# A change to a kernel

A Trainium2 kernel in raw Bass. Each change is traced through the code before it is run; then its result is given, and at the end why.

## The inputs

The reference program's inputs, by name, type and shape:

~~~text
x: float32 [1, 256, 512]
ctx_1024: float32 [1, 25088, 512]
L0_xattn_Wq: float32 [128, 512]
L0_xattn_bq: float32 [128]
L0_xattn_Wk: float32 [128, 512]
L0_xattn_bk: float32 [128]
L0_xattn_Wv: float32 [512, 512]
L0_xattn_bv: float32 [512]
L0_attn_W_kv_down: float32 [512, 128]
L0_attn_W_k_up: float32 [128, 512]
L0_attn_W_v_up: float32 [128, 512]
L0_attn_W_q: float32 [512, 512]
L0_attn_W_q_rope: float32 [512, 32]
L0_attn_W_k_rope: float32 [128, 32]
L0_attn_W_o: float32 [512, 512]
L0_ffn_gate_w: float32 [8, 512]
L0_ffn_wg: float32 [8, 512, 128]
L0_ffn_wu: float32 [8, 512, 128]
L0_ffn_wd: float32 [8, 128, 512]
~~~

## The kernel

This version passes the check below. Parts that the changes do not touch are left out, as marked.

~~~python
from contextlib import ExitStack
import concourse.bass as bass
from concourse import mybir
ALU = mybir.AluOpType
ACT = mybir.ActivationFunctionType
F32 = mybir.dt.float32
F32R = mybir.dt.float32r
BF16 = mybir.dt.bfloat16
U32 = mybir.dt.uint32
AX_X = mybir.AxisListType.X
P = 128
T = 256
D = 512
TILE = 2048
EPS = 1e-5
class Queues:
    def __init__(self, nc, ctx):
        self.nc, self.ctx = nc, ctx
        self.lists = {e: [] for e in ("sync", "scalar", "vector", "gpsimd", "tensor")}
        self.sems, self.count, self.seen = {}, {}, {}
    def put(self, eng, fn, waits=(), sig=None, inc=1):
        for m in waits:
            sem, value = m
            if self.seen.get((eng, sem), 0) < value:
                self.seen[(eng, sem)] = value
                self.lists[eng].append(("wait", self.sems[sem], value))
        if sig is None:
            self.lists[eng].append(("do", fn, None, 0))
            return None
        if sig not in self.sems:
            self.sems[sig] = self.ctx.enter_context(self.nc.semaphore("s_" + sig))
            self.count[sig] = 0
        self.count[sig] += inc
        self.lists[eng].append(("do", fn, self.sems[sig], inc))
        return sig, self.count[sig]
    def dma(self, eng, dst, src, sig, waits=()):
        return self.put(eng, lambda e: e.dma_start(dst, src), waits, sig, 16)
    def play(self, eng, e):
        for item in self.lists[eng]:
            if item[0] == "wait":
                e.wait_ge(item[1], item[2])
            else:
                ins = item[1](e)
                if item[2] is not None:
                    ins.then_inc(item[2], item[3])
def program(nc, x, ctxn, ctxt, wkt, wqt, wvt, bqk, bv, kvd, kup, vup, wq, qrope, krope, wo, gate, wg, wu, wd,
            cossin, ident, mask, iota, out):
    NB = ctxn.shape[0] // D
    SC = 1.0 / float(P) ** 0.5
    with ExitStack() as ctx:
        q = Queues(nc, ctx)
        put, dma = q.put, q.dma
        def sb(name, shape, dt=F32):
            return ctx.enter_context(nc.sbuf_tensor(name, shape, dt))
        def several(name, n, shape, dt=F32):
            with ExitStack() as group:
                return [group.enter_context(nc.sbuf_tensor(f"{name}{i}", shape, dt)) for i in range(n)]
        def once(name, shape, dt=F32):
            with nc.sbuf_tensor(name, shape, dt) as t:
                return t
        ps = [ctx.enter_context(nc.psum_tensor(f"ps{i}", [P, 1024], F32)) for i in range(4)]
        def bank(i):
            return ps[i // 2][:, 512 * (i % 2):512 * (i % 2) + 512]
        bqk_s = sb("bqk_s", [P, 2])
        id_s = sb("id_s", [P, P])
        x_s = sb("x_s", [P, 2, D])
        h_s = sb("h_s", [P, 2, D])
        yTh = once("yTh", [P, 4, T], F32R)
        hT = sb("hT", [P, 4, T])
# ... lines 70 to 85 left out
        kvd_s = sb("kvd_s", [P, 4, P])
# ... lines 87 to 105 left out
        def sm(name, shape, dt=F32):
            return stream.enter_context(nc.sbuf_tensor(name, shape, dt))
        rawt = sm("rawt", [P, TILE])
        rawn = sm("rawn", [P, TILE])
        th = sm("th", [P, TILE], F32R)
        tl = sm("tl", [P, TILE], F32R)
# ... lines 112 to 118 left out
        wkh = sm("wkh", [P, 512], F32R)
        wkl = sm("wkl", [P, 512], F32R)
# ... lines 121 to 127 left out
        wq_s = proj.enter_context(nc.sbuf_tensor("wq_s", [P, 4, D], F32))
# ... lines 129 to 140 left out
        def sa(name, shape, dt=F32):
            return att.enter_context(nc.sbuf_tensor(name, shape, dt))
        ckv = sa("ckv", [P, T])
        v_s = sa("v_s", [P, 2, D])
        qa = sa("qa", [P, 8, T])
        ka = sa("ka", [P, 8, T])
        rtx = ExitStack()
        rt = rtx.enter_context(nc.sbuf_tensor("rt", [32, 6, T], F32))
# ... lines 149 to 158 left out
        DX = [dma("sync", x_s[:, r, :], xr[:, r, :], f"dx{r}") for r in range(2)]
        DWK = dma("scalar", wk_s[:], wkt, "dwk")
        DID = dma("scalar", id_s[:], ident, "did")
        wq0 = zf
        DBK = dma("scalar", bqk_s[:], bqk, "dbk")
        ctn = ctxn.rearrange("(b p j) d -> b p (j d)", p=P, j=4)
        HALF = (slice(0, TILE // 2), slice(TILE // 2, TILE))
        n_rd, t_rd, n_ld, t_ld = {}, {}, {}, {}
        wst = h_s[:].rearrange("p a b -> p (a b)")
        def raw_t(b):
            return raw1 if b == 1 else rawt
        def load_t(b, k):
            old = [] if b < 2 else t_rd[0, k] if b == 2 else t_rd[b - 1, k]
            t_ld[b, k] = dma("sync", raw_t(b)[:, HALF[k]], ctxt[b][:, HALF[k]], f"dt{k}{'b' if b == 1 else ''}", old)
        KW = {}
        def raw_n(b, k):
            return wst if (b, k) == (1, 1) else rawn[:, HALF[k]]
        def load_n(b, k):
            old = [] if b == 0 else hm if (b, k) == (1, 1) else n_rd[0, 1] if (b, k) == (2, 1) else n_rd[b - 1, k]
            n_ld[b, k] = dma("sync", raw_n(b, k), ctn[b][:, HALF[k]], "dn1b" if (b, k) == (1, 1) else f"dn{k}", old)
        for k in range(2):
            load_t(0, k)
        DWQ = dma("sync", wq0[:, 0:512], wqt, "dwq")
        for k in range(2):
            load_t(1, k)
        for k in range(2):
            load_n(0, k)
        Th, Tl, Nh, Nl, KP, KPH, KPL, S, ZF, ZH, ZL, AV, ZA = ({} for _ in range(13))
        def split_t(b, k):
            n = HALF[k]
            free = [] if b == 0 else [KW[0], Tl[0, k]] if b == 1 else [KP[b - 1]]
            Th[b, k] = put("scalar", lambda e: e.activation(th[:, n], raw_t(b)[:, n], ACT.Copy), [t_ld[b, k], *free], "th")
            return lambda: split_tl(b, k)
        def split_tl(b, k):
            n = HALF[k]
            Tl[b, k] = put("vector", lambda e: e.tensor_tensor(tl[:, n], raw_t(b)[:, n], th[:, n], ALU.subtract),
                           [t_ld[b, k], Th[b, k]] + ([KP[0]] if b == 1 else []), "tl")
            t_rd[b, k] = [Th[b, k], Tl[b, k]]
            if b == 0:
                load_t(2, k)
            elif 2 <= b < NB - 1:
                load_t(b + 1, k)
        def split_n(b, k, later=False):
            n, s_ = HALF[k], b % 2
            av = [AV[b - 2]] if b >= 2 else [m for k_ in range(2) for m in t_rd[1, k_]] if b else []
            Nh[b, k] = put("scalar", lambda e: e.activation(nh[s_][:, n], raw_n(b, k), ACT.Copy), [n_ld[b, k]] + av, "nh")
            def low():
                Nl[b, k] = put("vector", lambda e: e.tensor_tensor(nl[s_][:, n], raw_n(b, k), nh[s_][:, n], ALU.subtract),
                               [n_ld[b, k], Nh[b, k]] + av, "nl")
                n_rd[b, k] = [Nh[b, k], Nl[b, k]]
                if (b, k) == (0, 1):
                    load_n(2, 1)
                elif b + 1 < NB and (b, k) != (1, 1):
                    load_n(b + 1, k)
            return low if later else low()
        WZ = put("gpsimd", lambda e: e.memset(wz[:], 0.0), (), "wz")
        for k in range(14):
            put("tensor", lambda e: e.matmul(bank(7), wz[:, 0:P], wz[:], start=True, stop=True), [WZ])
        Z0 = put("gpsimd", lambda e: e.memset(zacc[:], 0.0), (), "pz")
        ONE = put("gpsimd", lambda e: e.memset(one_s[:], 1.0), (), "pz")
        SQ0 = put("vector", lambda e: e.memset(sq[:], 1.0), (), "sq0")
        WARM = [put("scalar", lambda e: e.activation(sq[0:1, 1:2], sq[0:1, 0:1], ACT.Sqrt), [SQ0], "lnw")]
        WKH = put("scalar", lambda e: e.activation(wkh[:], wk_s[:], ACT.Copy), [DWK], "wkh")
        def stat(k, n=2):
            return st[:, k:k + n]
# ... lines 224 to 233 left out
        m = put("vector", lambda e: e.reciprocal(stat(26), stat(24)), [m], "ln")
        def first_keys(w, t, c, wait, opens=False, mark=None):
            n = slice(512 * c, 512 * c + 512)
            return put("tensor", lambda e: e.matmul(bank(0), w[:, c * P:(c + 1) * P], t[:, n], start=opens,
                                                    stop=mark == "kp"), wait, mark)
        def first_rows(r):
            h = put("vector", lambda e: e.tensor_scalar(h_s[:, r, :], x_s[:, r, :], mv[:, r, 0:1], stat(26 + r, 1),
                                                        ALU.subtract, ALU.mult), [m], "lnh")
            for k in range(4):
                f = put("tensor", lambda e, k=k: e.transpose(bank(6 + r)[:, k * P:(k + 1) * P],
                                                             h_s[:, r, k * P:(k + 1) * P], id_s[:]),
                        [h, DID], "lnt" if k == 3 else None)
            return f
        low_t = [split_t(0, k) for k in range(2)]
        hm = [first_rows(0)]
        for c in range(2):
            first_keys(wkh, th, c, [WKH, Th[0, 0]], opens=c == 0)
        hm.append(first_rows(1))
        WK = put("vector", lambda e: e.tensor_tensor(wkl[:], wk_s[:], wkh[:], ALU.subtract), [WKH], "wkl")
        for c in range(2):
            first_keys(wkl, th, c, [WK])
        load_n(1, 1)
        tp = [bank(6 + r).rearrange("p (c n) -> p c n", c=4) for r in range(2)]
        hm = [put("scalar", lambda e: e.activation(hT[:, :, 0:P], tp[0], ACT.Copy, scale=2.0), [hm[0]], "lne_a"),
              put("vector", lambda e: e.tensor_scalar(hT[:, :, P:T], tp[1], 2.0, None, ALU.mult), [hm[1]], "lne_v")]
        put("scalar", lambda e: e.activation(sq[0:1, 6:7], sq[0:1, 0:1], ACT.Sigmoid), [SQ0], "sgw")
        for low in low_t:
            low()
        for c in range(4):
            QP_PE = put("tensor", lambda e, c=c: e.matmul(bank(6)[:, 0:T], wq0[:, c * P:(c + 1) * P], hT[:, c, :],
                                                          start=(c == 0), stop=(c == 3)), hm + [DWQ], "qp" if c == 3 else None)
        for c in range(2, 4):
            first_keys(wkh, th, c, [Th[0, 1]])
        for c in range(2, 4):
            KW[0] = first_keys(wkl, th, c, [], mark="kw" if c == 3 else None)
        for c in range(4):
            KP[0] = first_keys(wkh, tl, c, [Tl[0, c // 2]], mark="kp" if c == 3 else None)
        def keys(b, steps=range(3)):
            passes = [(wkh, th), (wkl, th), (wkh, tl)]
            for i in steps:
                w, t = passes[i]
                for c in range(4):
                    tH, tL = Th[b, c // 2], Tl[b, c // 2]
                    wait = [WKH, tH] + [KPL[k] for k in (b - 2,) if k in KPL] if i == 0 else \
                        [WK] if i == 1 else [tL]
                    KP[b] = put("tensor", lambda e, w=w, t=t, c=c, i=i: e.matmul(
                        bank(b % 2), w[:, c * P:(c + 1) * P], t[:, c * 512:(c + 1) * 512],
                        start=(i == 0 and c == 0), stop=(i == 2 and c == 3)), wait, "kp" if (i, c) == (2, 3) else None)
        def key_parts(b):
            KPH[b] = put("scalar", lambda e: e.activation(kph[:], bank(b % 2), ACT.Identity, bias=bqk_s[:, 1:2]),
                         [KP[b], DBK] + ([S[b - 1]] if b else []), "kph")
            KPL[b] = put("vector", lambda e: e.scalar_tensor_tensor(
                out=kpl[:], in0=bank(b % 2), scalar=bqk_s[:, 1:2], in1=kph[:],
                op0=ALU.add, op1=ALU.subtract), [KPH[b]], "kpl")
        def scores(b):
            turns = [(j, i) for j in range(4) for i in range(3)] if b else [(j, i) for i in range(3) for j in range(4)]
            for j, i in turns:
                o = bank(2 + j // 2)[:, T * (j % 2):T * (j % 2) + T]
                js = slice(j * P, (j + 1) * P)
                k, w = [(kph, qph), (kph, qpl), (kpl, qph)][i]
                wait = [[KPH[b], QPH], [QP], [KPL[b]]][i] + [ZF[k] for k in (b - 1,) if k in ZF]
                m = put("tensor", lambda e, o=o, js=js, k=k, w=w, i=i, j=j: e.matmul(
                    o, k[:, js], w[:], start=(i == 0 and j % 2 == 0), stop=(i == 2 and j % 2 == 1)), wait,
                    "s" if (i == 2 and j % 2) else None)
                if (i, j % 2) == (2, 1):
                    S[b, j // 2] = m
            S[b] = m
        def weights(b):
            for g in range(2):
                gs = slice(512 * g, 512 * g + 512)
                m = put("scalar", lambda e, g=g, gs=gs: e.activation(zf[:, gs], bank(2 + g), ACT.Sigmoid, scale=SC),
                        [S[b, g]] + ([ZL[b - 1], ZA[b - 1]] if b else [QP_PE]), "zf")
            ZF[b] = m
            av = [AV[b - 2]] if b >= 2 else []
            ZH[b] = put("scalar", lambda e: e.activation(zh[b % 2][:], zf[:], ACT.Copy), [ZF[b]] + av, "zh")
            ZL[b] = put("vector", lambda e: e.tensor_tensor(zl[b % 2][:], zf[:], zh[b % 2][:], ALU.subtract), [ZH[b]] + av, "zl")
        def weight_sum(b):
            ZA[b] = put("vector", lambda e: e.tensor_tensor(zacc[:], zacc[:], zf[:], ALU.add),
                        [ZF[b], Z0] + ([ZA[b - 1]] if b else []), "za")
        def values(b, js=range(4), rs=(0, 1), sig="av"):
            n_h, n_l = nh[b % 2], nl[b % 2]
            two = [(j, r) for j in (0, 1) for r in rs]
            passes = [(zh[b % 2], n_h), (zl[b % 2], n_h), (zh[b % 2], n_l)]
            if b == 0:
                turns = [(j, r, i) for i in (0, 2, 1) for j, r in two] + [(j, r, i) for j in (2, 3) for r in rs for i in range(3)]
            elif len(rs) == 1 and js[0] == 0:
                turns = [(j, rs[0], i) for i in (0, 2, 1) for j in js[:2]] + [(j, rs[0], i) for j in js[2:] for i in range(3)]
            else:
                turns = []
                for j in js:
                    turns += [(j, r, i) for i in (0, 2, 1) for r in rs] if j == 0 else \
                        [(j, r, i) for r in rs for i in range(3)]
            for j, r, i in turns:
                z, n = passes[i]
                nH, nL = Nh[b, j // 2], Nl[b, j // 2]
                wait = {0: [ZH[b], nH], 1: [ZL[b]], 2: [nL]}[i]
                AV[b] = put("tensor", lambda e, z=z, n=n, i=i, j=j, r=r: e.matmul(
                    bank(4 + r), z[:, j * T + r * P:j * T + r * P + P], n[:, j * D:(j + 1) * D],
                    start=(b == 0 and i == 0 and j == 0), stop=(b == NB - 1 and i == 2 and j == 3)),
                    wait, sig if (j, r, i) == (3, rs[-1], 2) else None)
            return AV[b]
        low_t = [split_t(1, 0)]
        QPH = put("scalar", lambda e: e.activation(qph[:], bank(6)[:, 0:T], ACT.Identity, bias=bqk_s[:, 0:1]),
                  [QP_PE, DBK], "qph")
        QP = put("vector", lambda e: e.scalar_tensor_tensor(
            out=qpl[:], in0=bank(6)[:, 0:T], scalar=bqk_s[:, 0:1], in1=qph[:], op0=ALU.add, op1=ALU.subtract),
            [QPH], "qpl")
        key_parts(0)
        low_t.append(split_t(1, 1))
        for low in low_t:
            low()
        split_n(0, 0)
        late = [(kvd_s[:], kvd), (qr_s[:], qrope), (kr_s[:], krope), (kup_s[:], kup),
                (vup_s[:], vup), (gate_s[:], gate), (cs_s[:], cossin), (mk_s[:], mask), (io_s[:], iota), (bv_s[:], bv)]
        def flat(t):
            return t.rearrange("p a b -> p (a b)")
        ups = [tuple(flat(t[:, 2 * k:2 * k + 2]) for t in (wvt, wvh, wvl)) for k in range(2)]
        ups += [tuple(flat(t[:, c]) for t in m) for m in ((wg, wgh, wgl), (wu, wuh, wul)) for c in range(4)]
        UP, DUP = [], []
        def up_load(i):
            DUP.append(dma("sync", wst, ups[i][0], "dup", UP[-1:]))
        def up_split(i):
            _, hi, lo = ups[i]
            m = put("scalar", lambda e: e.activation(hi, wst, ACT.Copy), DUP[-1:], "uph")
            UP.append(put("vector", lambda e: e.tensor_tensor(lo, wst, hi, ALU.subtract), [m], "upl"))
        for b in range(NB):
            if b < NB - 1:
                scores(b)
                weights(b)
                keys(b + 1)
                if b == 0:
                    split_n(0, 1)
                weight_sum(b)
                key_parts(b + 1)
                for k in range(2):
                    if b + 2 < NB:
                        split_t(b + 2, k)()
                for k in range(2):
                    split_n(b + 1, k)
                if b >= 2 and late:
                    LATE = dma("sync", *late.pop(0), "dlate")
                elif b >= 16 and b % 2 and len(UP) < len(ups):
                    up_split(len(UP))
                if b >= 15 and b % 2 and len(DUP) < len(ups):
                    up_load(len(DUP))
                if b == NB - 3:
                    DWQ2 = dma("sync", wq_s[:], wq, "dwq2", t_rd[NB - 1, 0] + t_rd[NB - 1, 1] + [n_ld[NB - 1, 1]])
                if b == NB - 2:
                    DWO = dma("sync", wo_s[:], wo, "dwo", n_rd[NB - 1, 0] + n_rd[NB - 1, 1])
                    DWD = [dma("sync", wds[k][:], wd[:, 2 * k:2 * k + 2, :].rearrange("p a b -> p (a b)"), f"dwd{k}",
                               [KP[NB - 1]]) for k in range(2)]
            if b < NB - 2:
                values(b)
        last = NB - 1
        values(last - 1, rs=(0,))
        scores(last)
        weights(last)
        weight_sum(last)
        ZS = put("vector", lambda e: e.tensor_reduce(zsum[:], zacc[:].rearrange("p (j n) -> p n j", j=4), AX_X, ALU.add),
                 [ZA[last]], "zs")
        values(last - 1, (0, 1, 2), (1,))
        DONE = [values(last, rs=(0,), sig="av0")]
        values(last - 1, (3,), (1,))
        x1, y_s, yT = x_s, h_s, hT
        def half(r):
            return slice(r * P, r * P + P)
        def transposes(src, r, bk, wait, sig):
            for k in range(4):
                m = put("tensor", lambda e, k=k: e.transpose(bank(bk)[:, k * P:(k + 1) * P],
                                                             src[:, r, k * P:(k + 1) * P], id_s[:]),
                        wait, sig if k == 3 else None)
            return m
        def chunks(bk):
            return bank(bk).rearrange("p (c n) -> p c n", c=4)
        def table(fn):
            put("scalar", lambda e: e.activation(sq[0:1, 1:2], sq[0:1, 0:1], fn), [SQ0], None)
        def sum_out(r):
            return put("scalar", lambda e: e.activation(y_s[:, r, :], bank(4 + r), ACT.Copy), [DONE[r]], "ya")
        def sum_turned(r, bk, mark):
            hi = put("scalar", lambda e: e.activation(yTh[:, :, half(r)], chunks(bk), ACT.Copy), [mark], "yt_e")
            lo = put("vector", lambda e: e.tensor_tensor(yTl[:, :, half(r)], chunks(bk), yTh[:, :, half(r)], ALU.subtract),
                     [hi, ZS], "yt_l")
            return hi, lo
        def project_v(r, bk, wait):
            hi, lo = YT[r]
            for i, (t, w, mark) in enumerate(((yTh, wvh, hi), (yTh, wvl, hi), (yTl, wvh, lo))):
                for c in range(4):
                    m = put("tensor", lambda e, t=t, w=w, c=c, i=i: e.matmul(
                        bank(bk), t[:, c, half(r)], w[:, c, :], start=(i == 0 and c == 0), stop=(i == 2 and c == 3)),
                        [mark, UP[1], *wait], "xp" if (i, c) == (2, 3) else None)
            return m
        def split_o(k):
            n = slice(2 * k, 2 * k + 2)
            hi = put("scalar", lambda e: e.activation(flat(woh[:, n]), flat(wo_s[:, n]), ACT.Copy), [DWO], "woh")
            return lambda: put("vector", lambda e: e.tensor_tensor(flat(wol[:, n]), flat(wo_s[:, n]), flat(woh[:, n]),
                                                                   ALU.subtract), [hi], "wol")
        def col(r, k, n=1):
            return st[:, 32 * r + k:32 * r + k + n]
        def norm_stats(r, bk, wait):
            X = put("vector", lambda e: e.tensor_tensor(x1[:, r, :], bank(bk), x1[:, r, :], ALU.add), wait, "x1")
            m = put("vector", lambda e: e.bn_stats(col(r, 0, 6), x1[:, r, :]), [X], "ln")
            m = put("vector", lambda e: e.bn_aggr(col(r, 8, 2), col(r, 0, 6)), [m], "ln")
            m = put("vector", lambda e: e.tensor_scalar(col(r, 12), col(r, 9), EPS, None, ALU.add), [m], "ln")
            return X, put("scalar", lambda e: e.activation(col(r, 14), col(r, 12), ACT.Sqrt), [m], "lnq")
        def norm_rows(r, mark):
            m = put("vector", lambda e: e.reciprocal(col(r, 16), col(r, 14)), [mark], "ln")
            m = put("vector", lambda e: e.scalar_tensor_tensor(
                out=col(r, 18), in0=col(r, 12), scalar=col(r, 16), in1=col(r, 14), op0=ALU.mult, op1=ALU.add), [m], "ln")
            m = put("vector", lambda e: e.reciprocal(col(r, 20), col(r, 18)), [m], "ln")
            return put("vector", lambda e: e.tensor_scalar(h_s[:, r, :], x1[:, r, :], col(r, 8), col(r, 20),
                                                           ALU.subtract, ALU.mult), [m], "lnh")
        table(ACT.Sqrt)
        YA = sum_out(0)
        m = transposes(y_s, 0, 6, [YA], "yt")
        YT = [sum_turned(0, 6, m)]
        values(last, (0,), (1,))
        for r in range(2):
            m = put("tensor", lambda e, r=r: e.matmul(bank(0)[:, r:r + 1], zsum[:, half(r)], one_s[:],
                                                      start=True, stop=True), [ZS, ONE, KPL[last]], "zs1" if r else None)
        XM = [project_v(0, 2, [ZF[last]])]
        low_o = [split_o(k) for k in range(2)]
        ZR = put("vector", lambda e: e.tensor_copy(zcol[:], bank(0)[:, 0:2]), [m], "zr")
        for r in range(2):
            XB = put("vector", lambda e, r=r: e.scalar_tensor_tensor(
                out=x_s[:, r, :], in0=bv_s[:], scalar=zcol[:, r:r + 1], in1=x_s[:, r, :], op0=ALU.mult, op1=ALU.add),
                [ZR, LATE], "xb")
        low_o[0]()
        DONE.append(values(last, (1, 2, 3), (1,), sig="av1"))
        X1, RS = [None, None], [None, None]
        X1[0], RS[0] = norm_stats(0, 2, [XM[0], XB])
        YB = [put("scalar", lambda e, w=w: e.activation(y_s[:, 1, w], bank(5)[:, w], ACT.Copy), [DONE[1]], "ya")
              for w in (slice(0, T), slice(T, D))]
        HN = [norm_rows(0, RS[0])]
        for k in range(4):
            m = put("tensor", lambda e, k=k: e.transpose(bank(7)[:, k * P:(k + 1) * P], y_s[:, 1, k * P:(k + 1) * P],
                                                         id_s[:]), [YB[k // 2]], "yt" if k == 3 else None)
        n = transposes(h_s, 0, 0, [HN[0], ZR], "lnt")
        YT.append(sum_turned(1, 7, m))
        HT = [put("vector", lambda e: e.tensor_scalar(hT[:, :, half(0)], chunks(0), 2.0, None, ALU.mult), [n], "lne_v")]
        WOL = low_o[1]()
        XM.append(project_v(1, 3, []))
        def project(psum, weights_of, rows, wait, sig):
            for c in range(4):
                m = put("tensor", lambda e, c=c: e.matmul(psum, weights_of(c), hT[:, c, rows], start=(c == 0),
                                                          stop=(c == 3)), wait, sig if c == 3 else None)
            return m
        CKV, QR, KR, KT, VT = ({} for _ in range(5))
        def latents(r, b_c, b_q, b_k, b_v, wait):
            n = half(r)
            m = project(bank(b_c)[:, 0:P], lambda c: kvd_s[:, c, :], n, [HT[r], *wait], "ck")
            CKV[r] = put("scalar", lambda e: e.activation(ckv[:, n], bank(b_c)[:, 0:P], ACT.Copy), [m], "ckv")
            QR[r] = project(bank(b_q)[:, 0:P], lambda c: qr_s[:, c, :], n, [X1[r], YT[1][0]], "qr")
            KR[r] = put("tensor", lambda e: e.matmul(bank(b_c)[:, 0:P], kr_s[:], ckv[:, n], start=True, stop=True),
                        [CKV[r]], "kr")
            for t in range(4):
                KT[r] = put("tensor", lambda e, t=t: e.matmul(bank(b_k)[:, P * t:P * t + P], kup_s[:, P * t:P * t + P],
                                                              ckv[:, n], start=(t == 0), stop=(t == 3)), [X1[r]],
                            "k" if t == 3 else None)
            values_up(r, b_v, 0)
        def values_up(r, b_v, k):
            w = slice(T * k, T * k + T)
            VT[r] = put("tensor", lambda e: e.matmul(bank(b_v)[:, w], ckv[:, half(r)], vup_s[:, w], start=k == 0, stop=k == 1),
                        [], "v" if k else None)
        ROT, KA, QA, VE = {}, {}, {}, {}
        def turned(which, r, bk, mark):
            n, k = half(r), 3 * which
            put("vector", lambda e: e.tensor_tensor(rt[:, k, n], bank(bk)[0:32, 0:P], cs_s[0:32, n], ALU.mult), [mark], "rt")
            m = put("vector", lambda e: e.tensor_tensor(rt[:, k + 1, n], bank(bk)[32:64, 0:P], cs_s[32:64, n], ALU.mult),
                    [], "rt")
            return put("vector", lambda e: e.tensor_tensor(rt[:, k + 2, n], rt[:, k, n], rt[:, k + 1, n], ALU.add), [m], "rt")
        def spread(which, r, dst, mark):
            n, k = half(r), 3 * which
            for u in range(2):
                ROT[which, r] = put("vector", lambda e, u=u: e.tensor_copy(
                    dst[64 * u + 32:64 * u + 64, :, n], rt[:, k + 2:k + 3, n].to_broadcast([32, 8, P])), [mark], "ro")
        def k_copies(r, bk):
            src = bank(bk).rearrange("p (t n) -> p t n", t=4)
            for i in range(4):
                KA[r] = put("scalar", lambda e, i=i: e.activation(
                    ka[64 * (i % 2):64 * (i % 2) + 32, i // 2::2, half(r)], src[32 * i:32 * i + 32], ACT.Copy), [KT[r]], "ka")
        def q_copies(g, mark, src, slots):
            done = []
            for i in range(4):
                d, b = qa[64 * (i % 2):64 * (i % 2) + 32, slots(i), :], src[32 * i:32 * i + 32]
                if i % 2:
                    done.append(put("vector", lambda e, b=b, d=d: e.tensor_copy(d, b), [mark], "qav"))
                else:
                    done.append(put("scalar", lambda e, b=b, d=d: e.activation(d, b, ACT.Copy), [mark], "qaa"))
            QA[g] = done
        def query(t, o, wait):
            return project(o, lambda c: wq_s[:, c, P * t:P * t + P], slice(0, T), wait, "q")
        latents(0, 1, 2, 4, 6, [])
        X1[1], RS[1] = norm_stats(1, 3, [XM[1]])
        k_copies(0, 4)
        HN.append(norm_rows(1, RS[1]))
        m = transposes(h_s, 1, 0, [HN[1], HT[0]], "lnt")
        values_up(0, 6, 1)
        VE[0] = put("scalar", lambda e: e.activation(v_s[:, 0, :], bank(6), ACT.Copy), [VT[0]], "ve_a")
        HT.append(put("vector", lambda e: e.tensor_scalar(hT[:, :, half(1)], chunks(0), 2.0, None, ALU.mult), [m], "lne_v"))
        f = turned(0, 0, 2, QR[0])
        spread(0, 0, qa, f)
        latents(1, 5, 7, 3, 0, [YB[1]])
        values_up(1, 0, 1)
        table(ACT.Exp)
        KT0 = turned(1, 0, 1, KR[0])
        spread(1, 0, ka, KT0)
        k_copies(1, 3)
        query(0, bank(1)[:, 0:T], [KT0, HT[1], DWQ2])
        QT = query(1, bank(1)[:, T:2 * T], [])
        spread(0, 1, qa, turned(0, 1, 7, QR[1]))
        f = turned(1, 1, 5, KR[1])
        q_copies(0, QT, bank(1).rearrange("p (t n) -> p t n", t=2), lambda i: slice(i // 2, 4, 2))
        spread(1, 1, ka, f)
        QT = query(2, bank(2)[:, 0:T], [ROT[0, 0]])
        VE[1] = put("scalar", lambda e: e.activation(v_s[:, 1, :], bank(0), ACT.Copy), [VT[1]], "ve_a")
        units = [(0, list(range(8))), (1, list(range(4))), (0, list(range(8, 16)))] + \
            [(1, list(range(4 * k, 4 * k + 4))) for k in range(1, 4)]
        NU = len(units)
        SB, TB = ((4, 6), (5, 7)), (0, 3)
        SS, NM, EX, TR, WT, PV, AE, RR = ({} for _ in range(8))
        def sbank(p, u):
            return bank(SB[p % 2][u])
        def a_scores(p):
            qt, heads = units[p]
            n = P * (qt + 1)
            wait = [*QA[heads[-1] // 8], *ROT.values(), KA[0], KA[1], VE[0]] if p else \
                [*QA[0], ROT[0, 0], ROT[1, 0], KA[0], VE[0]]
            for i, h in enumerate(heads):
                u, k = h % 2, i // 2
                rows = slice(64 * u, 64 * u + 64)
                put("tensor", lambda e, h=h, u=u, k=k, rows=rows, i=i: e.matmul(
                    sbank(p, u)[:, n * k:n * k + n], qa[rows, h // 2, half(qt)], ka[rows, h // 2, 0:n],
                    start=(i < 2), stop=False), wait + ([EX[p - 2, u]] if p >= 2 else []))
            c = 512 // n
            for u in range(2):
                o = sbank(p, u).rearrange("p (c n) -> p c n", c=c)[:, :, n - P:n]
                SS[p, u] = put("tensor", lambda e, o=o: e.matmul(
                    o, mk_s[:, 1, :], mk_s[:, 0:1, :].to_broadcast([P, c, P]), start=False, stop=True), [], "ss")
        def a_max(p, u):
            qt, heads = units[p]
            c, k = 4 // (qt + 1), 2 * p + u
            v = sbank(p, u).rearrange("p (c n) -> p c n", c=c)
            m = put("vector", lambda e: e.tensor_reduce(sm_s[:, k, 0:c], v, AX_X, ALU.max), [SS[p, u]], "mx")
            NM[p, u] = put("vector", lambda e: e.tensor_scalar(sm_s[:, k, 4:4 + c], sm_s[:, k, 0:c], -0.125, None,
                                                               ALU.mult), [m], "mx")
        def a_exp(p, u):
            qt, heads = units[p]
            n, k, w = P * (qt + 1), 2 * p + u, w_s[2 * (p % 2) + u]
            for c in range(512 // n):
                h = heads[u + 2 * c]
                EX[p, u] = put("scalar", lambda e, c=c, h=h: e.activation(
                    w[:, n * c:n * c + n], sbank(p, u)[:, n * c:n * c + n], ACT.Exp,
                    bias=sm_s[:, k, 4 + c:5 + c], scale=0.125, accum_out=esum[:, qt, h:h + 1]),
                    [NM[p, u]] + ([TR[p - 2, u]] if p >= 2 else []), "ex")
        def a_trans(p, u):
            for c in range(4):
                TR[p, u] = put("tensor", lambda e, c=c: e.transpose(
                    bank(TB[u])[:, c * P:c * P + P], w_s[2 * (p % 2) + u][:, c * P:c * P + P], id_s[:]),
                    [EX[p, u]] + ([WT[p - 1, u]] if p else [VE[1], KA[1]]) + ([RR[0]] if p == 4 else []),
                    "tr" if c == 3 else None)
        def a_evac(p, u, eng):
            wait = [TR[p, u]] + ([PV[p - 2]] if p >= 2 else [])
            dst = wT[2 * (p % 2) + u]
            if eng == "scalar":
                WT[p, u] = put("scalar", lambda e: e.activation(dst[:], bank(TB[u]), ACT.Copy), wait, "wta")
            else:
                WT[p, u] = put("vector", lambda e: e.tensor_copy(dst[:], bank(TB[u])), wait, "wtv")
        def a_pv(p):
            qt, heads = units[p]
# ... lines 603 to 613 left out
        def a_sums(qt):
            m = put("vector", lambda e: e.reciprocal(einv[:, qt, :], esum[:, qt, :]),
                    [EX[p, u] for p in range(NU) if units[p][0] == qt for u in range(2)], "rc")
            return put("vector", lambda e: e.tensor_copy(
                eexp, einv[:, qt, :].rearrange("p (h o) -> p h o", o=1).to_broadcast([P, 16, 32])),
                [m] + ([RR[0]] if qt else []), "rc")
        def a_spread(qt, bk, wait):
            for t in range(4):
                f = put("tensor", lambda e, t=t: e.matmul(
                    bank(bk)[:, P * t:P * t + P], eexp[:, 4 * t:4 * t + 4, :].rearrange("p h o -> p (h o)"), id_s[:],
                    start=(t == 0), stop=(t == 3)), wait, "rr" if t == 3 else None)
            return f
        def a_spread_out(qt, bk, mark):
            RR[qt] = put("scalar", lambda e: e.activation(rr, bank(bk), ACT.Copy), [mark] + ([AE[0]] if qt else []), "rr_s")
        AH, AL = {}, {}
        def a_norm(qt):
            src = bank(1 + qt).rearrange("p (t n) -> p t n", t=4)
            r4 = rr[:].rearrange("p (t n) -> p t n", t=4)
            n = half(qt)
            done = [RR[qt]] + [PV[p] for p in range(NU) if units[p][0] == qt]
            AH[qt] = put("vector", lambda e: e.tensor_tensor(aTh[:, :, n], src, r4, ALU.mult), done, "ah")
            def rest():
                AE[qt] = put("vector", lambda e: e.tensor_tensor(aT[:, :, n], src, r4, ALU.mult), [], "ae")
                AL[qt] = put("vector", lambda e: e.tensor_tensor(aTl[:, :, n], aT[:, :, n], aTh[:, :, n], ALU.subtract),
                             [AE[qt]], "al")
            return rest
        def project_o(r, bk, wait):
            n = half(r)
            for i, (t, w, mark) in enumerate(((aTh, woh, AH[r]), (aTh, wol, AH[r]), (aTl, woh, AL[r]))):
                for c in range(4):
                    m = put("tensor", lambda e, t=t, w=w, c=c, i=i: e.matmul(
                        bank(bk), t[:, c, n], w[:, c, :], start=(i == 0 and c == 0), stop=(i == 2 and c == 3)),
                        [mark, WOL, *wait],
                        "wo" if (i, c) == (2, 3) else None)
            return m
        def turns(p):
            a_trans(p, 0)
            a_trans(p, 1)
        def maxima(p):
            a_max(p, 0)
            a_max(p, 1)
        def exps(p):
            a_exp(p, 0)
            a_exp(p, 1)
        a_scores(0)
        maxima(0)
        q_copies(1, QT, bank(2)[:, 0:T], lambda i: 4 + i // 2)
        QT = query(3, bank(1)[:, 0:T], QA[0])
        exps(0)
        q_copies(1, QT, bank(1)[:, 0:T], lambda i: 6 + i // 2)
        a_scores(1)
        maxima(1)
        turns(0)
        a_evac(0, 0, "scalar")
        a_evac(0, 1, "vector")
        exps(1)
        a_scores(2)
        maxima(2)
        a_pv(0)
        turns(1)
        a_evac(1, 0, "vector")
        a_evac(1, 1, "vector")
        exps(2)
        a_scores(3)
        maxima(3)
        turns(2)
        a_evac(2, 0, "scalar")
        a_evac(2, 1, "vector")
# ... lines 682 to 685 left out
        maxima(4)
        turns(3)
        a_evac(3, 0, "scalar")
        a_evac(3, 1, "vector")
# ... lines 690 to 702 left out
        XO = [project_o(0, 6, [EX[4, 1]])]
# ... lines 704 to 712 left out
        HN[0] = norm_rows(0, RS[0])
        a_pv(5)
        a_norm(1)()
        HP, LG, OH = {}, {}, {}
        def norm_turn(r, bk, wait):
            return transposes(h_s, r, bk, [HN[r], *wait], "lnt")
        def norm_parts(r, bk, m):
            n, t = half(r), chunks(bk)
            hi = put("scalar", lambda e: e.activation(hTh[:, :, n], t, ACT.Copy, scale=2.0), [m], "lne_h")
            lo = put("vector", lambda e: e.scalar_tensor_tensor(
                out=hTl[:, :, n], in0=t, scalar=2.0, in1=hTh[:, :, n], op0=ALU.mult, op1=ALU.subtract), [hi], "lne_l")
            full = put("scalar", lambda e: e.activation(hT[:, :, n], t, ACT.Copy, scale=2.0), [lo], "lne_a")
            HP[r] = [lo, full]
        def logits(r, bk, wait):
            for c in range(4):
                m = put("tensor", lambda e, c=c: e.matmul(bank(bk)[:, 0:8], hT[:, c, half(r)], gate_s[:, c, :],
                                                          start=(c == 0), stop=(c == 3)), [*HP[r], *wait],
                        "lg" if c == 3 else None)
            LG[r] = put("vector", lambda e: e.tensor_copy(lg[:, r, :], bank(bk)[:, 0:8]), [m], "gt")
            a = put("vector", lambda e: e.max(mx[:, r, :], lg[:, r, :]), [LG[r]], "gt")
            a = put("vector", lambda e: e.max_index(ix[:, r, :], mx[:, r, :], lg[:, r, :]), [a], "gt")
            a = put("vector", lambda e: e.tensor_copy(ixf[:, r:r + 1], ix[:, r, 0:1]), [a], "gt")
            OH[r] = put("vector", lambda e: e.tensor_scalar(oh[:, r, :], io_s[:], ixf[:, r:r + 1], None, ALU.is_equal),
                        [a], "gt")
        GU, GM, SQR, IT, TI, ITH, ITL, WD = ({} for _ in range(8))
        UB, IB = ((5, 7), (4, 0)), (3, 6)
        def experts_up(r, k, j, wait):
            wh, wl = ((wgh, wgl), (wuh, wul))[j]
            n = 0
            for c in range(4):
                for w, h in ((wh, hTh), (wl, hTh), (wh, hTl)):
                    n += 1
                    GU[r, k, j] = put("tensor", lambda e, w=w, h=h, c=c, n=n: e.matmul(
                        bank(UB[k][j]), h[:, c, half(r)], w[:, c, 4 * k:4 * k + 4, :].rearrange("p a b -> p (a b)"),
                        start=(n == 1), stop=(n == 12)), [HP[r][0], UP[-1], *wait], "gu" if n == 12 else None)
        def square(r, k):
            mask = oh[:, r, 4 * k:4 * k + 4].rearrange("p (e o) -> p e o", o=1).to_broadcast([P, 4, P])
            old = [IT[r - 1, k]] if r else []
            GM[r, k] = put("vector", lambda e: e.scalar_tensor_tensor(
                out=gm[k][:].rearrange("p (e n) -> p e n", e=4), in0=bank(UB[k][0]).rearrange("p (e n) -> p e n", e=4),
                scalar=0.0, in1=mask, op0=ALU.max, op1=ALU.mult), [GU[r, k, 0], OH[r]] + old, "gm")
            SQR[r, k] = put("scalar", lambda e: e.activation(g2[k][:], gm[k][:], ACT.Square), [GM[r, k]] + old, "g2")
        def inter(r, k):
            IT[r, k] = put("vector", lambda e: e.tensor_tensor(it[k][:], bank(UB[k][1]), g2[k][:], ALU.mult),
                           [SQR[r, k], GU[r, k, 1]] + ([TI[r - 1, k]] if r else []), "it")
        def turn(r, k, wait):
            for c in range(4):
                TI[r, k] = put("tensor", lambda e, c=c: e.transpose(bank(IB[k])[:, c * P:c * P + P],
                                                                    it[k][:, c * P:c * P + P], id_s[:]),
                               [IT[r, k], *wait] + ([ITL[r - 1, k]] if r else []), "ti" if c == 3 else None)
            old = [WD[r - 1, k]] if r else []
            ITH[r, k] = put("scalar", lambda e: e.activation(ith[k][:], bank(IB[k]), ACT.Copy), [TI[r, k]] + old, "ith")
            ITL[r, k] = put("vector", lambda e: e.tensor_tensor(itl[k][:], bank(IB[k]), ith[k][:], ALU.subtract),
                            [ITH[r, k]] + old, "itl")
        def down(r, k, wait, b=None, cols=slice(0, D), mark="wd"):
            o = bank(1 + r) if b is None else bank(b)[:, 0:T]
            for i in range(4):
                e_ = 4 * k + i
                n = half(i)
                for j, (t, w) in enumerate(((ith, wdh), (ith, wdl), (itl, wdh))):
                    m = put("tensor", lambda e, t=t, w=w, n=n, j=j, e_=e_: e.matmul(
                        o, t[k][:, n], w[:, e_, cols], start=(e_ == 0 and j == 0), stop=(e_ == 7 and j == 2)),
                        [ITH[r, k], ITL[r, k], WDP[e_ // 2], *wait], mark if (i, j) == (3, 2) else None)
            WD[r, k] = m
            return m
        WDP = []
        def down_part(k):
            n = slice(2 * k, 2 * k + 2)
            h_, l_ = (t[:, n].rearrange("p a b -> p (a b)") for t in (wdh, wdl))
            m = put("scalar", lambda e: e.activation(h_, wds[k % 2][:], ACT.Copy), [DWD[k], XO[1]], "wdh")
            WDP.append(put("vector", lambda e: e.tensor_tensor(l_, wds[k % 2][:], h_, ALU.subtract), [m], "wdl"))
            if k < 2:
                DWD.append(dma("sync", wds[k][:], wd[:, 2 * k + 4:2 * k + 6, :].rearrange("p a b -> p (a b)"),
                               f"dwd{k}", [WDP[k]]))
        outr = out.rearrange("a (r p) d -> p (a r) d", p=P)
        def store(r, mark, b, cols):
            m = put("vector", lambda e: e.tensor_tensor(o_s[:, r, cols], b, x1[:, r, cols], ALU.add), [mark], "o")
            return dma("sync", outr[:, r, cols], o_s[:, r, cols], "dout", [m])
# ... lines 791 to 796 left out
        HN[1] = norm_rows(1, RS[1])
# ... lines 798 to 827 left out
        for b, cols, wait in sides:
            down(1, 0, wait, b, cols)
        for b, cols, _ in sides:
            OUT = store(1, down(1, 1, [], b, cols), bank(b)[:, 0:T], cols)
# ... lines 832 to 834 left out
        def _(e):
            q.play("sync", e)
        @block.scalar
        def _(e):
            q.play("scalar", e)
        @block.vector
        def _(e):
            q.play("vector", e)
        @block.gpsimd
        def _(e):
            q.play("gpsimd", e)
        @block.tensor
        def _(e):
            q.play("tensor", e)
def kernel(**inputs):
# ... lines 850 to 855 left out
    def chunked(w):
        return c(w.reshape(4, P, -1).transpose(1, 0, 2))
# ... lines 858 to 860 left out
    def swapped(w):
        s = np.concatenate([w[:, 16:], w[:, :16]], 1)
        return np.concatenate([w, s, w, s], 1)
# ... lines 864 to 868 left out
    arrays = {
# ... lines 870 to 891 left out
        "iota": c(np.tile(np.arange(8, dtype=np.float32), (P, 1))),
# ... lines 893 to 895 left out
    for name, a in arrays.items():
        feed[f"in_{name}"] = a
        args.append(nc.dram_tensor(f"in_{name}", a.shape, mybir.dt.from_np(a.dtype), kind="ExternalInput").ap())
    args.append(nc.dram_tensor("out_0", (1, T, D), F32, kind="ExternalOutput").ap())
# ... lines 900 to 903 left out
~~~

## The check

Each version is built for the chip and then run in the instruction-level simulator with its race detector on. The run must end, and the outputs must be finite and agree with the reference within bounds. A version can fail by a data race, a semaphore race, a deadlock, NaN or inf, wrong values, a read of memory that it has not written, or a refusal by the build. The simulator fills memory that was never written with NaN and refuses most reads of bytes that still belong to an earlier tile.

## Change 1, to the kernel above

~~~diff
--- before.py
+++ after.py
@@ -179,10 +179,10 @@
         for k in range(2):
             load_t(0, k)
         DWQ = dma("sync", wq0[:, 0:512], wqt, "dwq")
+        load_n(0, 0)
         for k in range(2):
             load_t(1, k)
-        for k in range(2):
-            load_n(0, k)
+        load_n(0, 1)
         Th, Tl, Nh, Nl, KP, KPH, KPL, S, ZF, ZH, ZL, AV, ZA = ({} for _ in range(13))
         def split_t(b, k):
             n = HALF[k]
@@ -268,17 +268,16 @@
             KW[0] = first_keys(wkl, th, c, [], mark="kw" if c == 3 else None)
         for c in range(4):
             KP[0] = first_keys(wkh, tl, c, [Tl[0, c // 2]], mark="kp" if c == 3 else None)
-        def keys(b, steps=range(3)):
-            passes = [(wkh, th), (wkl, th), (wkh, tl)]
-            for i in steps:
-                w, t = passes[i]
-                for c in range(4):
-                    tH, tL = Th[b, c // 2], Tl[b, c // 2]
-                    wait = [WKH, tH] + [KPL[k] for k in (b - 2,) if k in KPL] if i == 0 else \
-                        [WK] if i == 1 else [tL]
-                    KP[b] = put("tensor", lambda e, w=w, t=t, c=c, i=i: e.matmul(
-                        bank(b % 2), w[:, c * P:(c + 1) * P], t[:, c * 512:(c + 1) * 512],
-                        start=(i == 0 and c == 0), stop=(i == 2 and c == 3)), wait, "kp" if (i, c) == (2, 3) else None)
+        EARLY = [(0, 0), (0, 1), (1, 0), (1, 1)]
+        LATER = [(0, 2), (0, 3), (1, 2), (1, 3), (2, 0), (2, 1), (2, 2), (2, 3)]
+        def keys(b, turns=None):
+            for i, c in turns or [(i, c) for i in range(3) for c in range(4)]:
+                w, t = [(wkh, th), (wkl, th), (wkh, tl)][i]
+                old = [KPL[b - 2]] if b >= 2 and i == 0 else []
+                wait = old + [WKH, WK, Tl[b, c // 2] if i == 2 else Th[b, c // 2]]
+                KP[b] = put("tensor", lambda e, w=w, t=t, c=c, i=i: e.matmul(
+                    bank(b % 2), w[:, c * P:(c + 1) * P], t[:, c * 512:(c + 1) * 512],
+                    start=(i == 0 and c == 0), stop=(i == 2 and c == 3)), wait, "kp" if (i, c) == (2, 3) else None)
         def key_parts(b):
             KPH[b] = put("scalar", lambda e: e.activation(kph[:], bank(b % 2), ACT.Identity, bias=bqk_s[:, 1:2]),
                          [KP[b], DBK] + ([S[b - 1]] if b else []), "kph")
@@ -332,17 +331,17 @@
                     start=(b == 0 and i == 0 and j == 0), stop=(b == NB - 1 and i == 2 and j == 3)),
                     wait, sig if (j, r, i) == (3, rs[-1], 2) else None)
             return AV[b]
-        low_t = [split_t(1, 0)]
+        low_n = split_n(0, 0, later=True)
         QPH = put("scalar", lambda e: e.activation(qph[:], bank(6)[:, 0:T], ACT.Identity, bias=bqk_s[:, 0:1]),
                   [QP_PE, DBK], "qph")
         QP = put("vector", lambda e: e.scalar_tensor_tensor(
             out=qpl[:], in0=bank(6)[:, 0:T], scalar=bqk_s[:, 0:1], in1=qph[:], op0=ALU.add, op1=ALU.subtract),
             [QPH], "qpl")
+        low_n()
+        split_t(1, 0)()
+        keys(1, EARLY)
         key_parts(0)
-        low_t.append(split_t(1, 1))
-        for low in low_t:
-            low()
-        split_n(0, 0)
+        split_t(1, 1)()
         late = [(kvd_s[:], kvd), (qr_s[:], qrope), (kr_s[:], krope), (kup_s[:], kup),
                 (vup_s[:], vup), (gate_s[:], gate), (cs_s[:], cossin), (mk_s[:], mask), (io_s[:], iota), (bv_s[:], bv)]
         def flat(t):
@@ -360,7 +359,7 @@
             if b < NB - 1:
                 scores(b)
                 weights(b)
-                keys(b + 1)
+                keys(b + 1, None if b else LATER)
                 if b == 0:
                     split_n(0, 1)
                 weight_sum(b)
@@ -469,7 +468,7 @@
                                                          id_s[:]), [YB[k // 2]], "yt" if k == 3 else None)
         n = transposes(h_s, 0, 0, [HN[0], ZR], "lnt")
         YT.append(sum_turned(1, 7, m))
-        HT = [put("vector", lambda e: e.tensor_scalar(hT[:, :, half(0)], chunks(0), 2.0, None, ALU.mult), [n], "lne_v")]
+        HT = [[put("vector", lambda e: e.tensor_scalar(hT[:, :, half(0)], chunks(0), 2.0, None, ALU.mult), [n], "lne_v")]]
         WOL = low_o[1]()
         XM.append(project_v(1, 3, []))
         def project(psum, weights_of, rows, wait, sig):
@@ -480,7 +479,7 @@
         CKV, QR, KR, KT, VT = ({} for _ in range(5))
         def latents(r, b_c, b_q, b_k, b_v, wait):
             n = half(r)
-            m = project(bank(b_c)[:, 0:P], lambda c: kvd_s[:, c, :], n, [HT[r], *wait], "ck")
+            m = project(bank(b_c)[:, 0:P], lambda c: kvd_s[:, c, :], n, [*HT[r], *wait], "ck")
             CKV[r] = put("scalar", lambda e: e.activation(ckv[:, n], bank(b_c)[:, 0:P], ACT.Copy), [m], "ckv")
             QR[r] = project(bank(b_q)[:, 0:P], lambda c: qr_s[:, c, :], n, [X1[r], YT[1][0]], "qr")
             KR[r] = put("tensor", lambda e: e.matmul(bank(b_c)[:, 0:P], kr_s[:], ckv[:, n], start=True, stop=True),
@@ -501,14 +500,17 @@
             m = put("vector", lambda e: e.tensor_tensor(rt[:, k + 1, n], bank(bk)[32:64, 0:P], cs_s[32:64, n], ALU.mult),
                     [], "rt")
             return put("vector", lambda e: e.tensor_tensor(rt[:, k + 2, n], rt[:, k, n], rt[:, k + 1, n], ALU.add), [m], "rt")
-        def spread(which, r, dst, mark):
+        def spread(which, r, dst, mark, u):
             n, k = half(r), 3 * which
-            for u in range(2):
-                ROT[which, r] = put("vector", lambda e, u=u: e.tensor_copy(
-                    dst[64 * u + 32:64 * u + 64, :, n], rt[:, k + 2:k + 3, n].to_broadcast([32, 8, P])), [mark], "ro")
-        def k_copies(r, bk):
+            d, a = dst[64 * u + 32:64 * u + 64, :, n], rt[:, k + 2:k + 3, n].to_broadcast([32, 8, P])
+            if u and r:
+                m = put("scalar", lambda e: e.activation(d, a, ACT.Copy), [mark], "roa")
+            else:
+                m = put("vector", lambda e: e.tensor_copy(d, a), [mark], "ro")
+            ROT.setdefault((which, r), []).append(m)
+        def k_copies(r, bk, part=range(4)):
             src = bank(bk).rearrange("p (t n) -> p t n", t=4)
-            for i in range(4):
+            for i in part:
                 KA[r] = put("scalar", lambda e, i=i: e.activation(
                     ka[64 * (i % 2):64 * (i % 2) + 32, i // 2::2, half(r)], src[32 * i:32 * i + 32], ACT.Copy), [KT[r]], "ka")
         def q_copies(g, mark, src, slots):
@@ -524,27 +526,35 @@
             return project(o, lambda c: wq_s[:, c, P * t:P * t + P], slice(0, T), wait, "q")
         latents(0, 1, 2, 4, 6, [])
         X1[1], RS[1] = norm_stats(1, 3, [XM[1]])
-        k_copies(0, 4)
+        k_copies(0, 4, range(2))
         HN.append(norm_rows(1, RS[1]))
-        m = transposes(h_s, 1, 0, [HN[1], HT[0]], "lnt")
+        m = transposes(h_s, 1, 0, [HN[1], *HT[0]], "lnt")
         values_up(0, 6, 1)
-        VE[0] = put("scalar", lambda e: e.activation(v_s[:, 0, :], bank(6), ACT.Copy), [VT[0]], "ve_a")
-        HT.append(put("vector", lambda e: e.tensor_scalar(hT[:, :, half(1)], chunks(0), 2.0, None, ALU.mult), [m], "lne_v"))
+        HT.append([put("vector", lambda e: e.tensor_scalar(hT[:, 0:2, half(1)], chunks(0)[:, 0:2], 2.0, None, ALU.mult),
+                       [m], "lne_v"),
+                   put("scalar", lambda e: e.activation(hT[:, 2:4, half(1)], chunks(0)[:, 2:4], ACT.Copy, scale=2.0),
+                       [m], "lne_a")])
+        k_copies(0, 4, range(2, 4))
         f = turned(0, 0, 2, QR[0])
-        spread(0, 0, qa, f)
+        spread(0, 0, qa, f, 0)
+        spread(0, 0, qa, f, 1)
         latents(1, 5, 7, 3, 0, [YB[1]])
         values_up(1, 0, 1)
+        VE[0] = put("scalar", lambda e: e.activation(v_s[:, 0, :], bank(6), ACT.Copy), [VT[0]], "ve_a")
         table(ACT.Exp)
-        KT0 = turned(1, 0, 1, KR[0])
-        spread(1, 0, ka, KT0)
+        f = KT0 = turned(1, 0, 1, KR[0])
+        spread(1, 0, ka, f, 0)
+        spread(1, 0, ka, f, 1)
         k_copies(1, 3)
-        query(0, bank(1)[:, 0:T], [KT0, HT[1], DWQ2])
+        query(0, bank(1)[:, 0:T], [KT0, *HT[1], DWQ2])
         QT = query(1, bank(1)[:, T:2 * T], [])
-        spread(0, 1, qa, turned(0, 1, 7, QR[1]))
+        f = turned(0, 1, 7, QR[1])
+        spread(0, 1, qa, f, 0)
+        spread(0, 1, qa, f, 1)
         f = turned(1, 1, 5, KR[1])
         q_copies(0, QT, bank(1).rearrange("p (t n) -> p t n", t=2), lambda i: slice(i // 2, 4, 2))
-        spread(1, 1, ka, f)
-        QT = query(2, bank(2)[:, 0:T], [ROT[0, 0]])
+        spread(1, 1, ka, f, 0)
+        QT = query(2, bank(2)[:, 0:T], ROT[0, 0])
         VE[1] = put("scalar", lambda e: e.activation(v_s[:, 1, :], bank(0), ACT.Copy), [VT[1]], "ve_a")
         units = [(0, list(range(8))), (1, list(range(4))), (0, list(range(8, 16)))] + \
             [(1, list(range(4 * k, 4 * k + 4))) for k in range(1, 4)]
@@ -556,8 +566,8 @@
         def a_scores(p):
             qt, heads = units[p]
             n = P * (qt + 1)
-            wait = [*QA[heads[-1] // 8], *ROT.values(), KA[0], KA[1], VE[0]] if p else \
-                [*QA[0], ROT[0, 0], ROT[1, 0], KA[0], VE[0]]
+            wait = [*QA[heads[-1] // 8], *(m for r in ROT.values() for m in r), KA[0], KA[1], VE[0]] if p else \
+                [*QA[0], *ROT[0, 0], *ROT[1, 0], KA[0], VE[0]]
             for i, h in enumerate(heads):
                 u, k = h % 2, i // 2
                 rows = slice(64 * u, 64 * u + 64)
@@ -658,6 +668,7 @@
         a_scores(0)
         maxima(0)
         q_copies(1, QT, bank(2)[:, 0:T], lambda i: 4 + i // 2)
+        spread(1, 1, ka, f, 1)
         QT = query(3, bank(1)[:, 0:T], QA[0])
         exps(0)
         q_copies(1, QT, bank(1)[:, 0:T], lambda i: 6 + i // 2)
~~~

### Trace

1. Hunks in order.
- a. `load_n(0, 0)` is issued before `load_t(1, k)` and `load_n(0, 1)` after; `rawn`, semaphores `dn0`, `dn1`.
- b. `keys` takes a list of turns, `EARLY` and `LATER`; banks 0 and 1, `th`, `tl`, semaphore `kp`.
- c. Prologue order becomes `split_n(0, 0)` high part, `QPH`, `QP`, `low_n`, `split_t(1, 0)`, `keys(1, EARLY)`, `key_parts(0)`, `split_t(1, 1)`.
- d. `keys(1, LATER)` at b = 0.
- e. `HT[0]` becomes a list; `latents` unpacks it.
- f. `spread` takes `u` and runs on scalar when `u and r` (new semaphore `roa`); `k_copies` takes a part.
- g. `HT[1]` is split into a vector and a scalar evacuation of `chunks(0)` (bank 0); `k_copies(0, 4)` is split; `VE[0]` moves later; the `spread` calls are rewritten.
- h. `a_scores` flattens `ROT`.
- i. `spread(1, 1, ka, f, 1)` is placed after `a_scores(0)`.

2. Hunk a. Can the sync queue block on something that needs a later DMA? For b = 0 `old` is empty in `load_n`, and for b < 2 in `load_t`, so all four loads issue without waits. Later entries, in trace order: `load_n(1, 1)` waits on `hm`, `load_t(2, k)` on `t_rd[0, k]`, `load_n(1, 0)` on `n_rd[0, 0]`. Each producer depends only on earlier loads. `dn0` goes to 16 for (0, 0) and to 32 for (1, 0); the second is issued only after `n_rd[0, 0]`, so one DMA per semaphore is in flight.

3. Hunks b, c, d: dictionary lookups at trace time. `keys(1, EARLY)` uses c in {0, 1} and i in {0, 1}, so only `Th[1, 0]`, set by `split_t(1, 0)()` one line above. `LATER` needs `Th[1, 1]`, `Tl[1, 0]` and `Tl[1, 1]`, all set before the loop. For b ≥ 2, `KPL[b - 2]` exists: `keys(2)` runs at loop trip 1, after `key_parts(0)`; `keys(NB - 1)` follows `key_parts(NB - 3)`. `split_n(0, 0, later=True)` returns `low`, called as `low_n()`.

4. The accumulation group in bank 1 is now open across `scores(0)`. `start` falls on (0, 0), the first of `EARLY`; `stop` and `kp` fall on (2, 3), the last of `LATER`. The two lists hold 4 + 8 = 12 turns, each once. `scores(0)` writes banks 2 and 3. The Trainium skill, PSUM — Partial Sum Buffer, states that a starting matmul clears written-bits only in the bank that holds its output, so the sum in bank 1 survives. `key_parts(0)` reads bank 0 while `EARLY` writes bank 1, which is a different bank. After `EARLY`, `KP[1]` is None, and its first reader, `key_parts(1)`, comes after `LATER` has set it.

5. Overwrites of `th` and `tl` by block 1. `Th[1, k]` waits on `[KW[0], Tl[0, k]]`; `KW[0]` marks the last block-0 matmul on `th`. `Tl[1, k]` waits on `KP[0]`, the last reader of `tl`. Is there a cycle? Scalar runs `Nh[0,0]`, `QPH`, `Th[1,0]`, `KPH[0]`, `Th[1,1]`. Vector runs `QP`, `Nl[0,0]`, `Tl[1,0]`, `KPL[0]`, `Tl[1,1]`. Tensor runs `EARLY` (needs `Th[1,0]`, which needs no later tensor work), then `scores(0)`. Every wait names a mark already traced, and each queue keeps trace order, so no cycle can form. `QPH` still waits on `QP_PE`, and `QP` on `QPH`.

6. Hunk g, the evacuation of bank 0. The writer is `m = transposes(h_s, 1, 0, [HN[1], *HT[0]], "lnt")`: four transposes fill columns 0 to 511 of bank 0, all 128 partitions, and the last raises `lnt`. `bank(0)` is `ps[0][:, 0:512]`, 512 × 4 = 2048 bytes per partition, exactly one bank. The new readers:
- vector: `tensor_scalar(hT[:, 0:2, half(1)], chunks(0)[:, 0:2], ...)`, wait `[m]`, columns 0 to 255;
- scalar: `activation(hT[:, 2:4, half(1)], chunks(0)[:, 2:4], ACT.Copy, scale=2.0)`, wait `[m]`, columns 256 to 511.

Both operands are legal for their engines. Does anything order one read against the other? Each `waits` list holds only `m`. Ahead of the scalar read the scalar queue holds `CKV[0]`, the `Sqrt` of `norm_stats(1, ...)` (waits on a vector `ln` mark traced earlier) and two `k_copies`; none waits on the new `lne_v` value. Ahead of the vector read is `HN[1]`, whose chain waits on `RS[1]`, a scalar mark older than the scalar read. `HN[1]` gates `m` itself, so vector is already idle at that wait, and scalar has only two copies to finish. Both engines are released by the same `lnt` increment and read bank 0 on the same four quadrants.

The same PSUM page states that any two engines on one bank and quadrant collide, a ScalarE read with a VectorE read included, and also when their columns are disjoint. This pair is a bank conflict that no semaphore orders.

7. The unchanged splits do not have this shape. The first `hm` pair reads `tp[0]` and `tp[1]`, banks 6 and 7. `q_copies` gives scalar the partitions 0–31 and 64–95 and vector 32–63 and 96–127, which are different quadrants. `norm_parts` chains `hi`, `lo`, `full` by waits. The pair in step 6 is the first with shared quadrants and no wait.

8. Next writers of bank 0. `latents(1, 5, 7, 3, 0, ...)` waits on `*HT[1]` at its first matmul, so `values_up(1, 0, 0)` follows both reads. The `hT` halves written are chunks 0–1 and 2–3, disjoint.

9. `k_copies(0, 4)` in two parts. Both wait on `KT[0]`; `KA[0]` ends as the fourth `ka` increment. Bank 4 is next written in `a_scores(0)`, which waits on `KA[0]`. `VE[0]` reads bank 6 after `VT[0]`, the marked second half; bank 6 is next written by `a_scores(0)`, which waits on `VE[0]`.

10. Scalar `spread`. (0, 1, u = 1) reads `rt[:, 2, 128:256]` after `f` and writes `qa[96:128, :, 128:256]`; `q_copies` writes partitions 0–31 and 64–95 of `qa`. (1, 1, u = 1) reads `rt[:, 5, 128:256]`; `f` still holds `turned(1, 1, 5, KR[1])`. `a_scores(0)` reads only columns 0 to 127 of `qa` and `ka`; `a_scores(1)` waits on all `ROT` marks, both `roa` among them. `query(2)` waits on both `ROT[0, 0]` marks before it overwrites bank 2. The reuse of `rt`'s bytes after `rtx` closes, and `a_pv`, are in lines left out. Whether the builder accepts a broadcast input and a partition shift on this activation, the Trainium skill does not say.

11. Weighing. The reordered stream and the moved copies close on their waits. The unordered vector and scalar reads of bank 0 in `HT[1]` are missing an edge on every schedule and start from one signal. A refusal of the scalar broadcast copy or a clash on `rt` is only possible. The forecast is a PSUM bank conflict reported as a data race at `HT[1]`.

Verdict before the run: it fails with a data race (chance of passing: 17 in 100).

### Result

The version failed with a data race.

~~~text
PsumBankConflict: PSUM bank conflict (core 0): Activation READ(ps0) and the earlier DVE READ(ps0) both use PSUM bank 0, partitions 0-31, and nothing orders them: the earlier instruction is DVE instruction #394 and engine Activation is only synchronized with DVE instructions through #393.
Prior Instruction I-2899 : DVE TensorScalarPtr wait:S[s_lnt]>=4 out=[dt.float32@hT_set+128:[[1024, 128], [256, 2], [1, 128]]] in=[dt.float32@ps0_set:[[1024, 128], [1, 256]], 2] op0=AluOpType.mult reverse0=False op1=AluOpType.bypass reverse1=False apply_transpose=False is_tensor_scalar_addr=False is_scalar_tensor_tensor=False is_tensor_tensor_scan=False negate_second_output=False  update:S[s_lne_v]++1
Current Instruction I-1679 : ACT Activation wait:S[s_lnt]>=4 out=[dt.float32@hT_set+640:[[1024, 128], [256, 2], [1, 128]]] in=[dt.float32@ps0_set+256:[[1024, 128], [1, 256]], 0, 2, 0] func=ActivationFunctionType.Copy  update:S[s_lne_a]++1
~~~

## Trying a fix

Step 6 found this fault: the message names its two reads of `ps0` bank 0 in `HT[1]`, Activation I-1679 and DVE I-2899 (instruction #394), both at `s_lnt` >= 4, with Activation synchronized only through #393. The scalar half must also wait on the vector half's `lne_v` mark, which orders them without undoing the split.

~~~diff
--- before.py
+++ after.py
@@ -532,7 +532,7 @@
         values_up(0, 6, 1)
         HT.append([put("vector", lambda e: e.tensor_scalar(hT[:, 0:2, half(1)], chunks(0)[:, 0:2], 2.0, None, ALU.mult),
-                       [m], "lne_v"),
-                   put("scalar", lambda e: e.activation(hT[:, 2:4, half(1)], chunks(0)[:, 2:4], ACT.Copy, scale=2.0),
-                       [m], "lne_a")])
+                       [m], "lne_v")])
+        HT[1].append(put("scalar", lambda e: e.activation(hT[:, 2:4, half(1)], chunks(0)[:, 2:4], ACT.Copy, scale=2.0),
+                         [m, HT[1][0]], "lne_a"))
         k_copies(0, 4, range(2, 4))
         f = turned(0, 0, 2, QR[0])
~~~

The scalar read now starts only after the vector read of bank 0 has completed, and the next writer still waits on both marks. No cycle arises: the vector read needs only `lnt` and earlier scalar marks. The printed banks of the other moved copies close on waits. What remains is a second fault behind the first, chiefly scalar `spread` reading `rt` after `maxima(0)`, if left-out lines let buffers share those bytes; that is possible but less likely. Chance of passing: 82 in 100.

The patched version passed the check.

The run confirms that the conflict is gone and that no second fault stops the check; the patched version was not run on a chip. The patch cures the fault and keeps the split, but gives up the overlap of its two reads. Making the vector half wait on `lne_a` instead would also order them. The forecast's doubt about buffers sharing `rt`'s bytes guessed at left-out lines; the run met no clash there.

## Why change 1 failed

The rule is in the message and in the Trainium skill, PSUM — Partial Sum Buffer: two engines may not use one bank and quadrant at once, reads against reads and disjoint columns included. By that page a chip is harmed too when the reads overlap: an error status and mostly wrong data for the readers. Before the change one vector instruction read all of `chunks(0)`, so no second engine read this result.

The trace in hindsight. Step 6 decided it and named the pair in the message. Step 7 tested three splits, not all, but its conclusion "The pair in step 6 is the first with shared quadrants and no wait" holds: the patched version adds one wait at this pair and nothing else, and its run met no other conflict. Steps 10 and 11 left two doubts, one resting on left-out lines. The patched version keeps the scalar broadcast `spread` and the later read of `rt`, so the builder accepts the first and the simulator finds no clash in the second; on a chip both are not run.

To carry over. When one PSUM evacuation is split between the vector and scalar engines, check that the two reads fall in different banks or different 32-partition quadrants, or that waits, direct or through other instructions, order one after the other; disjoint columns of one bank do not separate them.
